# A change to a kernel

A Trainium2 kernel in raw Bass. Each change is traced through the code before it is run; then its result is given, and at the end why.

## The inputs

The reference program's inputs, by name, type and shape:

~~~text
L0_attn_hidden_states: float32 [8, 256, 512]
L0_attn_w_in: float32 [1284, 512]
L0_attn_conv_w: float32 [768, 4]
L0_attn_conv_b: float32 [768]
L0_attn_A_log: float32 [4]
L0_attn_D: float32 [4]
L0_attn_dt_bias: float32 [4]
L0_attn_w_out: float32 [512, 512]
L0_attn_ln1_w: float32 [512]
L0_attn_ln2_w: float32 [512]
L0_attn_gate_w: float32 [1792, 512]
L0_attn_up_w: float32 [1792, 512]
L0_attn_down_w: float32 [512, 1792]
L0_ffn_W_up: float32 [512, 512]
L0_ffn_gate_w: float32 [4, 512]
L0_ffn_expert_bias: float32 [4]
L0_ffn_lora_A: float32 [4, 8, 512]
L0_ffn_lora_B: float32 [4, 512, 8]
~~~

## The kernel

This version passes the check below. Parts that the changes do not touch are left out, as marked.

~~~python
from contextlib import ExitStack
import concourse.bass as bass
from concourse import mybir
F32 = mybir.dt.float32
F16 = mybir.dt.float16
BF16 = mybir.dt.bfloat16
I32 = mybir.dt.int32
ALU = mybir.AluOpType
ACT = mybir.ActivationFunctionType
AX = mybir.AxisListType
P = 128
D = 512
KB = D // P
SEQ = 256
TILES = SEQ // P
GROUPS = 8
H = 4
TAPS = 4
FBLK = 14
XBC = 6
E = 4
# ... lines 22 to 29 stand in the diff
S_LATE = S_MIX + 3 * (FBLK - EARLY)
S_LIN = 52
UNITS = S_LIN + KB
SLOTS = UNITS + SHIFT
# ... lines 34 to 51 left out
    def __init__(self, eng, sem, per, wait=None):
        self.eng, self.sem, self.per, self.wait = eng, sem, per, wait or eng.wait_ge
    def group(self, g):
        self.g, self.k = g, 0
    def __call__(self, ins, wait=True):
# ... lines 57 to 60 left out
    def close(self):
        assert self.k == self.per, (self.sem, self.k)
def build(nc, x, w_in, w_dt, w_out, w_gate, w_up, w_down, w_lin, w_gl, lora_b, cols, rows, ln_rows, out):
# ... lines 64 to 66 left out
    with ctx:
        def sb(name, shape, dt=F32):
            return ctx.enter_context(nc.sbuf_tensor(name, shape, dt))
# ... lines 70 to 72 left out
        def sem(name):
            if name not in made:
                made[name] = ctx.enter_context(nc.semaphore(name))
            return made[name]
        W = sb("weights", [P, SLOTS, 512])
        wo = sb("w_out_t", [P, KB, 512])
        Wh = W[:].bitcast(F16).rearrange("p u (s n) -> p u s n", s=2)
        dt_raw = sb("dt_raw", [P, KB, H])[:]
        dt_w = sb("dt_w", [P, 2, KB, H], F16)
        gl_w = sb("gl_w", [P, 2, KB, E + E * R], F16)
# ... lines 83 to 93 left out
        ones = sb("ones", [P, P])
# ... lines 95 to 101 stand in the diff
        h01 = sb("h01", [P, TILES, D])
        hn = sb("hn", [P, TILES, D])
        ht = sb("ht", [P, 2, KB, SEQ], F16)
        pad = sb("conv_pad", [P, XBC, TAPS - 1 + SEQ])
        xbc = sb("xbc", [P, XBC, SEQ])
        sz = sb("silu_z", [P, H, SEQ])
        tok = sb("tok", [P, 3, P])
# ... lines 109 to 111 left out
        dts = sb("dts", [P, 6, TILES, H])
        a_t = sb("a_t", [P, TILES, H])
        ra = sb("ra", [P, TILES, H, P])
        dec = sb("dec", [P, TILES, H, P])
        w0 = sb("w0", [P, H])
        tdt = hn[:].rearrange("p t (h q) -> p t h q", h=H)
        xw = hn[:, 0].rearrange("p (h q) -> p h q", h=H)
        ce = hn[:, 1].rearrange("p (h q) -> p h q", h=H)
        y = sb("y", [P, H, SEQ])
        ss = sb("sumsq", [P, 2, TILES])
        h2t = sb("h2t", [P, 2, KB, SEQ], F16)
# ... lines 123 to 128 stand in the diff
        h3t = sb("h3t", [P, 2, KB, SEQ], F16)
        gl_raw = h3t[:, 1].rearrange("p k q -> p (k q)").bitcast(F32)[:, 0:KB * (E + E * R)]\
# ... lines 131 to 148 left out
        GU = [ps("gu0"), ps("gu1")]
        ACC = [ps("acc0"), ps("acc1")]
        WA = [ps("wa0"), ps("wa1"), ps("wa2")]
        WC = ps("wc")
        T_IN, T_GATE, T_UP, T_DOWN, T_LIN = range(5)
# ... lines 154 to 169 stand in the diff
        def pieces_of(t):
# ... lines 171 to 221 stand in the diff
            return GU[0] if alone(g) and b == 1 else WC
        def u_bank(g, j):
            return ACC[j] if alone(g) else WC
        split_d, split_p, small_split = sem("split_d"), sem("split_p"), sem("small_split")
        s_piece = [sem(f"piece{n}_loaded") for n in range(len(PIECES))]
        wo_loaded = sem("wo_loaded")
        small_loaded, lora_loaded = sem("small_loaded"), sem("lora_loaded")
        x_loaded, xc_loaded, stored = sem("x_loaded"), sem("xc_loaded"), sem("stored")
        masks_made = sem("masks_made")
        def prev(g, per, k, eng, s):
            if not (isinstance(g, int) and g == 0):
# ... lines 233 to 239 stand in the diff
                step(i + 1, i, i - 1)
            step(None, GROUPS - 1, GROUPS - 2)
            step(None, None, GROUPS - 1)
        @block.sync
        def _(sp):
# ... lines 245 to 277 left out
        def _(pool):
# ... lines 279 to 282 left out
            nc.gpsimd.memset(pad[:, :, 0:TAPS - 1], 0.0).then_inc(masks_made, 1)
            nc.gpsimd.memset(c_half[:, 0:2], -0.5).then_inc(masks_made, 1)
            nc.gpsimd.memset(c_half[:, 2:4], -1.0).then_inc(masks_made, 1)
            pool.wait_ge(masks_made, 7)
            nc.gpsimd.affine_select(out=ident[:], in_=ident[:], compare_op=ALU.not_equal, fill=1.0, base=0,
                                    pattern=[[-1, P]], channel_multiplier=1).then_inc(masks_made, 1)
            nc.gpsimd.affine_select(out=tri[:], in_=tri[:], compare_op=ALU.is_ge, fill=0.0, base=0,
                                    pattern=[[1, P]], channel_multiplier=-1).then_inc(masks_made, 1)
            nc.gpsimd.affine_select(out=below[:], in_=below[:], compare_op=ALU.is_gt, fill=0.0, base=0,
                                    pattern=[[-1, P]], channel_multiplier=1).then_inc(masks_made, 1)
            pool.wait_ge(masks_made, 10)
# ... lines 294 to 315 stand in the diff
                chain(nc.gpsimd.tensor_scalar(dst, var, factor, shift, ALU.mult, ALU.add))
                nc.gpsimd.tensor_tensor(dst, dst, c_half[:, 0:TILES], ALU.pow).then_inc(ready, 1)
            def a_norm(g):
                wait_apart(sem("stats_a_ready"), g + 1)
                inv_std(chain_a, s_a[:, 1], mv_a[:, :, 1], 1.0 + EPS, EPS * EPS, sem("rstd2_a_ready"))
                inv_std(chain_a, s_a[:, 0], mv_a[:, :, 1], 1.0, EPS, sem("rstd_a_ready"))
            def a_scan_in(g):
# ... lines 323 to 329 left out
            def a_tdt(g):
                for j in range(TILES):
                    nc.gpsimd.tensor_tensor(tdt[:, j], tri[:].unsqueeze(1).broadcast_to([P, H, P]),
                                            dts[:, 4, j].unsqueeze(2).broadcast_to([P, H, P]), ALU.mult)\
                        .then_inc(sem("tdt_ready"), 1)
            def a_xd(g):
                prev(g, 2, 2, pool, sem("o_ps_ready"))
                wait_apart(sem("xbc_ready"), g * 3 + 1)
                for h in range(H):
                    nc.gpsimd.tensor_scalar(y[:, h], xbc[:, 0], rowt[:, 4 + h:5 + h], None, ALU.mult)\
                        .then_inc(sem("xd_ready"), 1)
            def a_xw(g):
# ... lines 342 to 353 stand in the diff
                inv_std(chain_a, ss[:, 1], ss[:, 0], 1.0 / D, EPS, sem("rms_ready"))
# ... lines 355 to 363 left out
            def step(a, b, c):
                if a is not None:
                    chain_a.group(a)
                if c is not None:
# ... lines 368 to 393 stand in the diff
                if a is not None:
                    a_ce(a)
# ... lines 396 to 398 left out
                if a is not None:
                    a_rms(a)
                    chain_a.close()
# ... lines 402 to 407 stand in the diff
            chain_a = Chain(eng, sem("act_a"), 2)
# ... lines 409 to 430 stand in the diff
                    prev(g, 2, 2, eng, sem("z_ps_ready"))
                    nc.scalar.activation(ht[:, 0, 2 * b:2 * b + 2].rearrange("p k s -> p (k s)"),
                                         WA[b][:], ACT.Copy).then_inc(sem("ht_hi"), 1)
            XB_BANK = [2, 0, 1]
            def a_conv(g, b):
# ... lines 436 to 440 left out
                    prev(g, 1, 1, eng, sem("ce_ready"))
                    prev(g, 4, 4, eng, sem("xd_ready"))
                for m in range(2):
                    c = 2 * b + m
                    nc.scalar.activation(xbc[:, c], src[:, m * SEQ:(m + 1) * SEQ], ACT.Identity,
                                         bias=conv_b[:, c:c + 1],
                                         scale=cw[:, c * TAPS + TAPS - 1:c * TAPS + TAPS])\
                        .then_inc(sem("tap_ready"), 1)
                nc.scalar.activation(pad[:, 2 * b:2 * b + 2, TAPS - 1:],
                                     src[:].rearrange("p (m s) -> p m s", m=2), ACT.Copy)\
                    .then_inc(sem("pad_ready"), 1)
            def a_silu(g, b):
                eng.wait_ge(sem("conv_ready"), g * XBC + 2 * b + 2)
                nc.scalar.activation(xbc[:, 2 * b:2 * b + 2], xbc[:, 2 * b:2 * b + 2], ACT.Silu)\
                    .then_inc(sem("xbc_ready"), 1)
# ... lines 456 to 462 stand in the diff
                chain_a(nc.scalar.activation(dts[:, 1], dts[:, 0], ACT.Abs))
                chain_a(nc.scalar.activation(dts[:, 2], dts[:, 1], ACT.Exp, scale=-1.0))
                nc.scalar.activation(dts[:, 3], dts[:, 2], ACT.Ln, bias=1.0).then_inc(sem("log_ready"), 1)
            def a_tok(g):
                eng.wait_ge(sem("tok_ps_ready"), g + 1)
                prev(g, 2, 2, eng, sem("y_ps_ready"))
                nc.scalar.activation(tok[:].rearrange("p m s -> p (m s)"), WA[2][:, 0:3 * P], ACT.Copy)\
                    .then_inc(sem("tok_ready"), 1)
            def a_exp(g, n):
# ... lines 472 to 485 stand in the diff
                if j == 0:
                    prev(g, 2, 2, eng, sem("h2t_ps_ready"))
                nc.scalar.activation(hn[:, j], h01[:, j], ACT.Square, accum_out=ss[:, 0, j:j + 1])\
                    .then_inc(sem("sumsq_ready"), 1)
            def a_t2(g):
                for b in range(2):
                    eng.wait_ge(sem("h2t_ps_ready"), g * 2 + b + 1)
                    prev(g, FBLK, FBLK, eng, sem("gu_ready"))
                    nc.scalar.activation(h2t[:, 0, 2 * b:2 * b + 2].rearrange("p k s -> p (k s)"),
                                         WA[1 + b][:], ACT.Copy).then_inc(sem("h2t_hi"), 1)
# ... lines 496 to 522 left out
            def c_u(g, j):
                eng.wait_ge(sem("u_ps_ready"), g * 2 + j + 1)
                nc.scalar.activation(h3[:, j], u_bank(g, j)[:], ACT.Copy, scale=inv_lin).then_inc(sem("u_ready"), 1)
# ... lines 526 to 532 left out
                    8: lambda g: c_u(g, 0), 9: lambda g: c_u(g, 1)}
# ... lines 534 to 544 stand in the diff
                    if a is not None and f in A_AT:
                        A_AT[f](a)
                    if c is not None and f in C_AT:
# ... lines 548 to 553 stand in the diff
            setup = Chain(dve, sem("dve_setup"), 0)
            setup.group(0)
# ... lines 556 to 558 left out
            chain_a = Chain(dve, sem("dve_a"), 20, wait_apart)
            chain_c = Chain(dve, sem("dve_c"), 19, wait_apart)
            def ln_row(n):
# ... lines 562 to 571 left out
            def prep_norms(n):
# ... lines 573 to 575 left out
                nc.vector.tensor_tensor_reduce(
# ... lines 577 to 580 left out
                    .then_inc(sem("gram_read"), 1)
                dve.wait_ge(sem("gram_read"), m + 1)
            def small_max(raw, col):
                m = norms[:, col:col + 1]
                setup(nc.vector.tensor_reduce(m, raw, AX.XY, ALU.max, apply_absolute_value=True))
# ... lines 586 to 594 stand in the diff
                for t in range(t0, t1):
                    nc.vector.tensor_scalar(square[:, (t - t0) * P:(t - t0 + 1) * P], ident[:], big[:, t:t + 1],
# ... lines 597 to 603 stand in the diff
                setup(nc.vector.tensor_scalar(m, m, TINY_SQ, BF_SLACK, ALU.max, ALU.mult))
                setup(nc.vector.tensor_single_scalar(m.bitcast(I32), m.bitcast(I32), 24, ALU.logical_shift_right))
                setup(nc.vector.tensor_scalar(m.bitcast(I32), m.bitcast(I32), -1, EXP_TOP, ALU.mult, ALU.add))
# ... lines 607 to 612 stand in the diff
                    setup(nc.vector.tensor_scalar(cw[:], conv_w, inv_in, None, ALU.mult))
# ... lines 614 to 620 stand in the diff
                    setup(nc.vector.tensor_scalar(up_to_act, act_scale, inv_up, None, ALU.mult))
                if c == 2:
# ... lines 623 to 634 stand in the diff
                setup(nc.vector.tensor_tensor(lora_rest, lora_raw, lora_1[:], ALU.subtract))
                setup(nc.vector.tensor_copy(lora_2[0:n], lora_rest[0:n]))
                setup(nc.vector.tensor_tensor(lora_2[0:n], lora_rest[0:n], lora_2[0:n], ALU.subtract))
                setup(nc.vector.tensor_copy(lora_2[n:2 * n], lora_raw[n:2 * n]))
# ... lines 639 to 664 stand in the diff
                chain(nc.vector.bn_aggr(mv[:, 0], st[:, 0]), wait=False)
                nc.vector.bn_aggr(mv[:, 1], st[:, 1]).then_inc(done, 1)
            def a_stats(g):
                dve.wait_ge(x_loaded, g * 16 + 16)
                prev(g, 1, 1, dve, sem("rstd_a_ready"))
                stats(chain_a, xa, stats_a, mv_a, sem("stats_a_ready"))
            def a_center(g):
# ... lines 672 to 693 left out
                                            ALU.subtract).then_inc(sem("ht_ready"), 1)
            def a_conv(g, b):
                dve.wait_ge(sem("pad_ready"), g * 3 + b + 1)
# ... lines 697 to 703 left out
                            ins.then_inc(sem("conv_ready"), 1)
# ... lines 705 to 709 left out
                        dve.wait_ge(sem("conv_part"), g * 6 + b * 2 + k + 1)
# ... lines 711 to 717 stand in the diff
                dve.wait_ge(sem("log_ready"), g + 1)
                v, e, log, t, s = dts[:, 0], dts[:, 2], dts[:, 3], dts[:, 1], dts[:, 5]
# ... lines 720 to 731 left out
            def flat(t):
                return t.rearrange("p h q -> p (h q)")
            def a_dec(g, j):
                dve.wait_ge(sem("exp_ready"), g * 3 + j + 1)
# ... lines 736 to 742 left out
            def a_att(g, j):
                dve.wait_ge(sem("att_ps_ready"), g * 2 + j + 1)
                nc.vector.tensor_tensor(flat(dec[:, j]), flat(dec[:, j]), WA[[2, 1][j]][:], ALU.mult)\
                    .then_inc(sem("attw_ready"), 1)
# ... lines 747 to 749 left out
                dve.wait_ge(sem("sz_ready"), g * 2 + 2)
# ... lines 751 to 755 left out
            def a_h1(g, j):
                dve.wait_ge(sem("o_ps_ready"), g * 2 + j + 1)
                nc.vector.tensor_tensor(h01[:, j], WA[[2, 0][j]][:], h01[:, j], ALU.add)\
                    .then_inc(sem("h1_ready"), 1)
            def a_h2(g, j):
                dve.wait_ge(sem("rms_ready"), g + 1)
                nc.vector.scalar_tensor_tensor(hn[:, j], h01[:, j], ss[:, 1, j:j + 1], lnt[:, 1],
                                               ALU.mult, ALU.mult).then_inc(sem("h2_ready"), 1)
# ... lines 764 to 856 left out
            A_AT = {1: lambda g: a_t1(g), 2: lambda g: a_conv(g, 0), 3: lambda g: (a_conv(g, 1), a_dtv(g)),
# ... lines 858 to 860 left out
                    12: lambda g: (a_h2(g, 0), a_h2(g, 1))}
            C_AT = {1: lambda g: c_x1(g), 2: lambda g: c_stats2(g), 3: lambda g: c_h3(g), 4: lambda g: c_t3(g, 0),
# ... lines 863 to 885 stand in the diff
                    if f == 0:
                        if a is not None and not (isinstance(a, int) and a == 0):
# ... lines 888 to 898 left out
                if b is not None:
# ... lines 900 to 905 stand in the diff
            def mm(dst, left, right, start, stop):
                return nc.tensor.matmul(dst, left, right, start=start, stop=stop)
            PAIRS = [(0, 0), (0, 1), (1, 0)]
            def split_product(dst, lefts, rights, start=True, stop=True):
                todo = [(lf[a], rt[b]) for lf, rt in zip(lefts, rights) for a, b in PAIRS]
                for n, (lf, rt) in enumerate(todo):
                    last = mm(dst, lf, rt, start and n == 0, stop and n == len(todo) - 1)
                return last
            def weight(u, k):
                return [Wh[:, u, s, k * P:(k + 1) * P] for s in range(2)]
            def tokens(t, k, j=None):
                q = slice(0, SEQ) if j is None else slice(j * P, j * P + P)
                return [t[:, s, k, q] for s in range(2)]
            def transposed(src, bank, b, ready):
                for k in range(2):
                    for j in range(TILES):
# ... lines 922 to 939 stand in the diff
                        last = mm(gram_bank(n)[:, (u - a) * P:(u - a + 1) * P], v, v, k == 0, k == KB - 1)
                last.then_inc(sem("gram_ready"), 1)
            def spread(c):
                t0, t1 = CHAINS[c]
                pe.wait_ge(sem("diag_ready"), t1)
                mm(WC[:, 0:(t1 - t0) * P], ones[:], square[:, 0:(t1 - t0) * P], True, True)\
                    .then_inc(sem("spread_ready"), 1)
            def a_t1(g):
# ... lines 948 to 953 left out
            def channels(g, units, bank, ready):
                for m, u in enumerate(units):
                    if isinstance(g, int) and g == 0:
                        wait_split(pe, [u])
                    last = split_product(bank[:, m * SEQ:(m + 1) * SEQ], [weight(u, k) for k in range(KB)],
                                         [tokens(ht, k) for k in range(KB)])
                last.then_inc(ready, 1)
            def a_in(g, b):
                pe.wait_ge(sem("ht_ready"), g * 2 + 2)
                if b == 0:
# ... lines 964 to 979 stand in the diff
                for n, (c, j) in enumerate([(0, 0), (0, 1), (1, 0)]):
                    last = nc.tensor.transpose(WA[2][:, n * P:(n + 1) * P], xbc[:, c, j * P:(j + 1) * P], ident[:])
                last.then_inc(sem("tok_ps_ready"), 1)
            def flat(t):
# ... lines 984 to 990 stand in the diff
                mm(WA[[0, 1, 0][n]][:], (below if n < TILES else ones)[:], flat(ra[:, min(n, 1)]), True, True)\
                    .then_inc(sem("dec_ps_ready"), 1)
            def a_att(g, j):
                if j == 0:
                    pe.wait_ge(sem("tok_ready"), g + 1)
                    pe.wait_ge(sem("xbc_ready"), g * 3 + 3)
                else:
                    pe.wait_ge(sem("exp_ready"), g * 3 + 2)
                q = slice(j * P, j * P + P)
                mm(WA[[2, 1][j]][:], xbc[:, 1, q], xbc[:, 2:6, q], True, True)\
                    .then_inc(sem("att_ps_ready"), 1)
# ... lines 1002 to 1008 stand in the diff
                    mm(WA[0][:], tok[:, 0], flat(dec[:, 0]), True, True).then_inc(sem("y_ps_ready"), 1)
                else:
                    pe.wait_ge(sem("attw_ready"), g * 2 + 2)
                    pe.wait_ge(sem("state_ready"), g + 1)
# ... lines 1013 to 1019 stand in the diff
# ... lines 1020 to 1022 left out
                for k in range(KB):
                    last = mm(bank[:], y[:, k, j * P:(j + 1) * P], wo[:, k], k == 0, k == KB - 1)
                last.then_inc(sem("o_ps_ready"), 1)
            def a_t2(g):
# ... lines 1027 to 1109 left out
            A_AT = {1: lambda g: a_t1(g), 2: lambda g: a_in(g, 0), 3: lambda g: (a_in(g, 1), a_in(g, 2), a_dt(g)),
# ... lines 1111 to 1113 left out
                    10: lambda g: a_o(g, 0), 11: lambda g: a_o(g, 1), 13: lambda g: a_t2(g)}
# ... lines 1115 to 1129 stand in the diff
                        pe.wait_ge(sem("lora_split"), 2)
# ... lines 1131 to 1136 left out
                    if c is not None and f in C_AT:
# ... lines 1138 to 1143 stand in the diff
    return f % RING
# ... lines 1145 to 1182 left out
~~~

## The check

Each version is built for the chip and then run in the instruction-level simulator with its race detector on. The run must end, and the outputs must be finite and agree with the reference within bounds. A version can fail by a data race, a semaphore race, a deadlock, NaN or inf, wrong values, a read of memory that it has not written, or a refusal by the build. The simulator fills memory that was never written with NaN and refuses most reads of bytes that still belong to an earlier tile. The race detector takes semaphore waits and drains, with what follows from them, as order. Queue order serves between TensorE's matmuls and transposes, except in the row-tile case below; on another engine it does not order a compute instruction's write after an earlier compute instruction's read, whatever the distance. It also counts as data races, when nothing orders them, two engines on one PSUM bank and 32-partition quadrant, reads included; two matmuls from different row tiles of one tiling mode into one bank and quadrant; and two Pool instructions in which different Q7 cores both read or both write the same 16 partitions, the cores being counted from each operand's start partition. A wait on an engine's compute instruction covers its earlier compute instructions. Most reads of SBUF or PSUM bytes last written under another tensor's name are refused, padding included.

## Change 1, to the kernel above

~~~diff
--- before.py
+++ after.py
@@ -22,8 +22,8 @@
 R = 8
 EPS = 1e-5
 SHIFT = 4
-EARLY = 6
-AHEAD = 2
+EARLY = 3
+AHEAD = 1
 S_GU = 10
 S_DOWN = S_GU + 2 * EARLY
 S_MIX = S_DOWN + AHEAD
@@ -95,7 +95,7 @@
         sv = sb("scale_v", [P, 5])
         iv = sb("scale_inv", [P, 5])
         big = sb("biggest", [P, 5])
-        norms = sb("norms", [P, 20])
+        norms = sb("norms", [P, 21])
         bound = sb("bound", [P, 10])
         c_half = sb("minus_half", [P, 4])
         xa = sb("xa", [P, TILES, D])
@@ -123,6 +123,8 @@
         h1b = sb("h1b", [P, TILES, D])
         sg = sb("sg", [P, 2, SEQ])
         act = sb("act", [P, 4, 2, SEQ], F16)
+        first_xw, first_ce = [act[:, 2 * m:2 * m + 2].rearrange("p r s q -> p (r s q)").bitcast(F32)
+                              .rearrange("p (h q) -> p h q", h=H) for m in range(2)]
         mlp = W[:, UNITS:UNITS + TILES]
         x1 = W[:, UNITS + TILES:SLOTS]
         h3 = sb("h3", [P, TILES, D])
@@ -154,16 +156,16 @@
         inv_in, inv_gate, inv_up, inv_down_w, inv_lin = [iv[:, t:t + 1] for t in range(5)]
         inv_dt, inv_gl = inv_in, inv_lin
         CHAINS = [(T_IN, T_GATE), (T_GATE, T_DOWN), (T_DOWN, T_LIN + 1)]
-        NORM_COLS = [(0, 6), (6, 10), (10, 14), (14, 18), (18, 20)]
-        DT_COL, GL_COL = 5, 19
+        NORM_COLS = [(0, 6), (6, 10), (10, 14), (14, 19), (19, 21)]
+        DT_COL, GL_COL = 5, 20
         act_scale = bound[:, 0:1]
         up_to_act = bound[:, 1:2]
         inv_down = bound[:, 2:3]
         ln_scale = bound[:, 4:6]
-        FS = [(0, 4), (4, EARLY), (EARLY, 10), (10, FBLK)]
+        FS = [(0, EARLY), (EARLY, 7), (7, 11), (11, FBLK)]
         PIECES = [(T_IN, a, a + 2) for a in range(0, 10, 2)]
         PIECES += [(t, a, b) for a, b in FS for t in (T_GATE, T_UP)]
-        PIECES += [(T_DOWN, a, b) for a, b in ((0, AHEAD), (AHEAD, 6), (6, 10), (10, FBLK))]
+        PIECES += [(T_DOWN, a, b) for a, b in ((0, AHEAD), (AHEAD, 5), (5, 9), (9, 12), (12, FBLK))]
         PIECES += [(T_LIN, 0, KB)]
         SOURCE = {T_IN: w_in, T_GATE: w_gate, T_UP: w_up, T_DOWN: w_down, T_LIN: w_lin}
         SLOT = {T_IN: lambda u: u, T_GATE: s_gate, T_UP: s_up, T_DOWN: s_down, T_LIN: lambda k: S_LIN + k}
@@ -171,51 +173,42 @@
             return [n for n, p in enumerate(PIECES) if p[0] == t]
         def raw_of(n):
             t, a, b = PIECES[n]
-            first, step = SLOT[t](a) + SHIFT, SLOT[t](a + 1) - SLOT[t](a)
+            first, step = SLOT[t](a) + SHIFT, SLOT[t](a + 1) - SLOT[t](a) if b > a + 1 else 1
             return W[:, first:first + step * (b - a - 1) + 1:step]
         def norm_col(n):
             t = PIECES[n][0]
             return NORM_COLS[t][0] + pieces_of(t).index(n)
-        in_order = {}
-        def at(step, f, *jobs):
-            in_order.setdefault((step, f), []).extend(jobs)
-        def grams(t, *ns):
-            return [("gram", t, pieces_of(t)[n]) for n in ns]
-        def split(t, *us):
-            return ("split", t, [SLOT[t](u) for u in us])
-        at(0, 0, *grams(T_IN, 0, 1, 2))
-        at(0, 2, *grams(T_IN, 3, 4), ("diag", 0, None), ("scale", 0, None), split(T_IN, 0, 1, 2, 3, 4, 5))
-        at(0, 3, ("small", T_IN, None), split(T_IN, 6, 7, 8, 9))
-        at(0, 4, *grams(T_GATE, 0), *grams(T_UP, 0), *grams(T_GATE, 1), *grams(T_UP, 1))
-        at(0, 5, *grams(T_GATE, 2), *grams(T_UP, 2))
-        at(0, 6, *grams(T_GATE, 3), *grams(T_UP, 3), ("diag", 1, None), ("scale", 1, None))
-        for f in range(EARLY):
-            at(0, 6 + f, split(T_GATE, f), split(T_UP, f))
-        at(0, 11, *grams(T_DOWN, 0, 1, 2))
-        at(0, 12, *grams(T_DOWN, 3), *grams(T_LIN, 0), ("diag", 2, None))
-        at(0, 13, ("scale", 2, None), split(T_DOWN, 0, 1))
-        for f in range(FBLK - EARLY):
-            at(1, f, split(T_GATE, f + EARLY), split(T_UP, f + EARLY), split(T_DOWN, f + AHEAD))
-        at(1, 8, split(T_DOWN, 10, 11))
-        at(1, 9, split(T_DOWN, 12, 13))
-        at(1, 10, split(T_LIN, 0, 1))
-        at(1, 11, split(T_LIN, 2, 3))
-        at(1, 12, ("small", T_LIN, None))
-        at(1, 13, ("lora", None, None))
-        order = [u for key in sorted(in_order) for kind, _, us in in_order[key] if kind == "split" for u in us]
-        assert order == list(range(UNITS))
-        path = {u: "p" if 6 <= u < S_GU or u >= S_GU and u % 3 == 2 else "d" for u in order}
+        IN, GATE, UP, DOWN, LIN = [pieces_of(t) for t in range(5)]
+        def slots(t, *us):
+            return [SLOT[t](u) for u in us]
+        later = {f: [(T_GATE, slots(T_GATE, f + EARLY)), (T_UP, slots(T_UP, f + EARLY)),
+                     (T_DOWN, slots(T_DOWN, f + AHEAD))] for f in range(FBLK - EARLY)}
+        later[11] = [(T_DOWN, slots(T_DOWN, 12, 13))]
+        later[12] = [(T_LIN, slots(T_LIN, 0, 1, 2, 3))]
+        order = list(range(UNITS))
+        path = {u: "p" if 6 <= u < S_GU or u in slots(T_UP, *range(1, FBLK)) else "d" for u in order}
+        by_pool = [u for u in order if path[u] == "p"]
         rank = {u: sum(path[v] == path[u] for v in order[:u]) for u in order}
-        gram_order = [n for key in sorted(in_order) for kind, _, n in in_order[key] if kind == "gram"]
-        assert sorted(gram_order) == list(range(len(PIECES)))
+        gram_order = IN + [n for m in range(4) for n in (GATE[m], UP[m])] + DOWN + LIN
         chain_of = {t: c for c, (a, b) in enumerate(CHAINS) for t in range(a, b)}
+        matrix_of = {SLOT[t](u): t for t, a, b in PIECES for u in range(a, b)}
         def wait_split(eng, units):
             for p, s in (("d", split_d), ("p", split_p)):
                 n = max([rank[u] + 1 for u in units if path[u] == p], default=0)
                 if n:
                     eng.wait_ge(s, n)
         def gram_bank(n):
-            return (GU + ACC)[gram_order.index(n) % 4]
+            return ACC[gram_order.index(n) % 2]
+        def head(g):
+            return isinstance(g, int) and g == 0
+        def z_bank(g, b):
+            return GU[b] if head(g) else WA[b]
+        def dt_bank(g):
+            return WC if head(g) else WA[2]
+        def xw_of(g):
+            return first_xw if head(g) else xw
+        def ce_of(g):
+            return first_ce if head(g) else ce
         def alone(g):
             return isinstance(g, int) and g == GROUPS - 1
         def h3t_bank(g, b):
@@ -233,7 +226,6 @@
                 eng.wait_ge(s, g * per - per + k)
         block = ctx.enter_context(nc.Block())
         def steps(eng, step):
-            step(0, None, None)
             step(1, 0, None)
             step(2, 1, 0)
             with eng.Fori(2, GROUPS - 1) as i:
@@ -294,22 +286,20 @@
             def wait_apart(s, value):
                 pool.wait_ge(s, value)
                 pool.sem_inc(sem("pool_waited"), 1)
-            def prepare(step, f):
-                for kind, t, what in in_order.get((step, f), []):
-                    units = [u for u in what if path[u] == "p"] if kind == "split" else []
-                    def lo(u):
-                        pool.wait_ge(sem("hi_done"), u + 1)
-                        nc.gpsimd.tensor_tensor(Wh[:, u, 1], W[:, u + SHIFT], Wh[:, u, 0], ALU.subtract)\
-                            .then_inc(split_p, 1)
-                    for m, u in enumerate(units):
-                        if m == 0:
-                            pool.wait_ge(sem("scale_ready"), chain_of[t] + 1)
-                        nc.gpsimd.tensor_scalar(W[:, u + SHIFT], W[:, u + SHIFT], sv[:, t:t + 1], None, ALU.mult)\
-                            .then_inc(sem("scaled_p"), 1)
-                        if m:
-                            lo(units[m - 1])
-                    if units:
-                        lo(units[-1])
+            def scaled(u):
+                t = matrix_of[u]
+                pool.wait_ge(sem("scale_ready"), chain_of[t] + 1)
+                nc.gpsimd.tensor_scalar(W[:, u + SHIFT], W[:, u + SHIFT], sv[:, t:t + 1], None, ALU.mult)\
+                    .then_inc(sem("scaled_p"), 1)
+            def rest(u):
+                pool.wait_ge(sem("hi_done"), u + 1)
+                nc.gpsimd.tensor_tensor(Wh[:, u, 1], W[:, u + SHIFT], Wh[:, u, 0], ALU.subtract)\
+                    .then_inc(split_p, 1)
+            def prepare(*fs):
+                for u in [u for f in fs for _, us in later.get(f, []) for u in us if path[u] == "p"]:
+                    if rank[u] + 1 < len(by_pool):
+                        scaled(by_pool[rank[u] + 1])
+                    rest(u)
             chain_a = Chain(pool, sem("pool_a"), 3, wait_apart)
             chain_c = Chain(pool, sem("pool_c"), 3, wait_apart)
             def inv_std(chain, dst, var, factor, shift, ready):
@@ -342,12 +332,12 @@
                 pool.wait_ge(sem("w0_ready"), g + 1)
                 pool.wait_ge(sem("tok_ready"), g + 1)
                 prev(g, 2, 2, pool, sem("y_ps_ready"))
-                nc.gpsimd.tensor_tensor(xw[:], tok[:, 0].unsqueeze(1).broadcast_to([P, H, P]),
+                nc.gpsimd.tensor_tensor(xw_of(g), tok[:, 0].unsqueeze(1).broadcast_to([P, H, P]),
                                         w0[:].unsqueeze(2).broadcast_to([P, H, P]), ALU.mult)\
                     .then_inc(sem("xw_ready"), 1)
             def a_ce(g):
                 pool.wait_ge(sem("exp_ready"), g * 3 + 3)
-                nc.gpsimd.tensor_tensor(ce[:], ce[:], xbc[:, 2:6, P:SEQ], ALU.mult)\
+                nc.gpsimd.tensor_tensor(ce_of(g), ce_of(g), xbc[:, 2:6, P:SEQ], ALU.mult)\
                     .then_inc(sem("ce_ready"), 1)
             def a_rms(g):
                 wait_apart(sem("sumsq_ready"), g * 2 + 2)
@@ -368,26 +358,22 @@
                     chain_c.group(c)
                 if a is not None:
                     a_norm(a)
-                if isinstance(a, int) and a == 0:
-                    prepare(0, 0)
                 if c is not None:
                     norm_c(c, 1, 1.0)
                     norm_c(c, 2, ACT_SCALE)
                 if b is not None:
                     b_copy(b)
                 def prepare_at(*blocks):
-                    for f in blocks if isinstance(a, int) and a <= 1 else []:
-                        prepare(a, f)
-                if isinstance(a, int) and a == 1:
-                    prepare(1, 0)
-                prepare_at(1, 2, 3)
+                    if isinstance(a, int) and a == 1:
+                        prepare(*blocks)
+                prepare_at(0, 1, 2)
                 if a is not None:
                     a_xd(a)
-                prepare_at(4, 5)
+                prepare_at(3, 4)
                 if a is not None:
                     a_scan_in(a)
                     a_tdt(a)
-                prepare_at(6, 7)
+                prepare_at(5, 6, 7)
                 if a is not None:
                     a_xw(a)
                 prepare_at(8)
@@ -402,6 +388,31 @@
                 prepare_at(12, 13)
                 if c is not None:
                     chain_c.close()
+            def first():
+                chain_a.group(0)
+                a_norm(0)
+                scaled(6)
+                scaled(7)
+                rest(6)
+                scaled(8)
+                rest(7)
+                scaled(9)
+                rest(8)
+                rest(9)
+                a_scan_in(0)
+                a_tdt(0)
+                a_xd(0)
+                a_xw(0)
+                a_ce(0)
+                a_rms(0)
+                chain_a.close()
+                u1, u2 = slots(T_UP, 1, 2)
+                scaled(u1)
+                scaled(u2)
+                rest(u1)
+                scaled(by_pool[rank[u2] + 1])
+                rest(u2)
+            first()
             steps(pool, step)
         @block.scalar
         def _(eng):
@@ -409,22 +420,27 @@
             def prep_a():
                 eng.wait_ge(small_loaded, 64)
                 nc.scalar.activation(neg_a[:], rowt[:, 0:4], ACT.Exp).then_inc(sem("exp_a_log"), 1)
-            def prepare(step, f):
-                for kind, t, what in in_order.get((step, f), []):
-                    if kind == "small":
-                        raw, w = (dt_raw, dt_w) if t == T_IN else (gl_raw, gl_w)
-                        eng.wait_ge(sem("small_scaled"), 1 + (t == T_LIN))
-                        nc.scalar.activation(w[:, 0], raw, ACT.Copy).then_inc(sem("small_hi"), 1)
-                    for u in what if kind == "split" else []:
-                        if u >= SHIFT:
-                            wait_split(eng, [u - SHIFT])
-                        if path[u] == "p":
-                            eng.wait_ge(sem("scaled_p"), rank[u] + 1)
-                            nc.scalar.activation(Wh[:, u, 0], W[:, u + SHIFT], ACT.Copy).then_inc(sem("hi_done"), 1)
-                        else:
-                            eng.wait_ge(sem("scale_ready"), chain_of[t] + 1)
-                            nc.scalar.activation(Wh[:, u, 0], W[:, u + SHIFT], ACT.Copy, scale=sv[:, t:t + 1])\
-                                .then_inc(sem("hi_done"), 1)
+            def small_hi(t):
+                raw, w = (dt_raw, dt_w) if t == T_IN else (gl_raw, gl_w)
+                eng.wait_ge(sem("small_scaled"), 1 + (t == T_LIN))
+                nc.scalar.activation(w[:, 0], raw, ACT.Copy).then_inc(sem("small_hi"), 1)
+            def upper_halves(units):
+                for u in units:
+                    t = matrix_of[u]
+                    if u >= SHIFT:
+                        wait_split(eng, [u - SHIFT])
+                    if path[u] == "p":
+                        eng.wait_ge(sem("scaled_p"), rank[u] + 1)
+                        nc.scalar.activation(Wh[:, u, 0], W[:, u + SHIFT], ACT.Copy).then_inc(sem("hi_done"), 1)
+                    else:
+                        eng.wait_ge(sem("scale_ready"), chain_of[t] + 1)
+                        nc.scalar.activation(Wh[:, u, 0], W[:, u + SHIFT], ACT.Copy, scale=sv[:, t:t + 1])\
+                            .then_inc(sem("hi_done"), 1)
+            def prepare(f):
+                for t, units in later.get(f, []):
+                    upper_halves(units)
+                if f == 12:
+                    small_hi(T_LIN)
             def a_t1(g):
                 for b in range(2):
                     eng.wait_ge(sem("ht_ps_ready"), g * 2 + b + 1)
@@ -456,7 +472,7 @@
             def a_z(g, b):
                 eng.wait_ge(sem("z_ps_ready"), g * 2 + b + 1)
                 prev(g, 2, 2, eng, sem("y_ready"))
-                nc.scalar.activation(sz[:, 2 * b:2 * b + 2], WA[b][:].rearrange("p (m s) -> p m s", m=2),
+                nc.scalar.activation(sz[:, 2 * b:2 * b + 2], z_bank(g, b)[:].rearrange("p (m s) -> p m s", m=2),
                                      ACT.Silu, scale=inv_in).then_inc(sem("sz_ready"), 1)
             def a_dt(g):
                 eng.wait_ge(sem("dtv_ready"), g + 1)
@@ -472,14 +488,14 @@
                 eng.wait_ge(sem("dec_ps_ready"), g * 3 + n + 1)
                 if n == 0:
                     prev(g, 2, 2, eng, sem("y_ps_ready"))
-                if n == 2:
+                if n == 2 and not head(g):
                     eng.wait_ge(sem("decdt_ready"), g * 2 + 2)
-                dst = dec[:, n] if n < TILES else ce[:]
+                dst = dec[:, n] if n < TILES else ce_of(g)
                 nc.scalar.activation(dst.rearrange("p h q -> p (h q)"), WA[[0, 1, 0][n]][:], ACT.Exp)\
                     .then_inc(sem("exp_ready"), 1)
             def a_state(g):
                 eng.wait_ge(sem("st_ps_ready"), g + 1)
-                nc.scalar.activation(xw[:].rearrange("p h q -> p (h q)"), WA[2][:], ACT.Copy)\
+                nc.scalar.activation(xw_of(g).rearrange("p h q -> p (h q)"), WA[2][:], ACT.Copy)\
                     .then_inc(sem("state_ready"), 1)
             def a_sumsq(g, j):
                 eng.wait_ge(sem("h1_ready"), g * 2 + j + 1)
@@ -534,11 +550,9 @@
             def step(a, b, c):
                 if a is not None:
                     chain_a.group(a)
-                if isinstance(a, int) and a == 0:
-                    prep_a()
                 for f in range(FBLK):
-                    if isinstance(a, int) and a <= 1:
-                        prepare(a, f)
+                    if isinstance(a, int) and a == 1:
+                        prepare(f)
                     if b is not None:
                         b_silu(b, f)
                         b_hi(b, f)
@@ -548,6 +562,34 @@
                         C_AT[f](c)
                 if a is not None:
                     chain_a.close()
+            def first():
+                chain_a.group(0)
+                prep_a()
+                a_t1(0)
+                small_hi(T_IN)
+                upper_halves(range(0, 9))
+                a_conv(0, 0)
+                upper_halves([9])
+                a_dt(0)
+                a_silu(0, 0)
+                a_conv(0, 1)
+                a_conv(0, 2)
+                a_tok(0)
+                a_exp(0, 0)
+                a_exp(0, 1)
+                a_exp(0, 2)
+                a_silu(0, 1)
+                a_silu(0, 2)
+                a_z(0, 0)
+                a_z(0, 1)
+                a_state(0)
+                a_sumsq(0, 0)
+                a_sumsq(0, 1)
+                upper_halves(range(S_GU, S_GU + 3))
+                a_t2(0)
+                upper_halves(range(S_GU + 3, S_MIX))
+                chain_a.close()
+            first()
             steps(eng, step)
         @block.vector
         def _(dve):
@@ -586,9 +628,6 @@
                 setup(nc.vector.tensor_tensor(m, m, m, ALU.mult))
             def prep_diag(c):
                 t0, t1 = CHAINS[c]
-                if c == 2:
-                    dve.wait_ge(lora_loaded, 32)
-                    small_max(gl_raw, GL_COL)
                 for t in range(t0, t1):
                     a, b = NORM_COLS[t]
                     setup(nc.vector.tensor_reduce(big[:, t:t + 1], norms[:, a:b], AX.X, ALU.max))
@@ -597,7 +636,7 @@
                                             None, ALU.mult).then_inc(sem("diag_ready"), 1)
             def prep_scale(c):
                 t0, t1 = CHAINS[c]
-                m, s, r = big[:, t0:t1], sv[:, t0:t1], iv[:, t0:t1]
+                m, s = big[:, t0:t1], sv[:, t0:t1]
                 dve.wait_ge(sem("spread_ready"), c + 1)
                 setup(nc.vector.tensor_reduce(m, WC[:, 0:(t1 - t0) * P].rearrange("p (t n) -> p t n", n=P),
                                               AX.X, ALU.max))
@@ -607,6 +646,9 @@
                 nc.vector.tensor_single_scalar(s.bitcast(I32), m.bitcast(I32), 23, ALU.logical_shift_left)\
                     .then_inc(sem("scale_ready"), 1)
                 dve.wait_ge(sem("scale_ready"), c + 1)
+            def prep_inverse(c):
+                t0, t1 = CHAINS[c]
+                s, r = sv[:, t0:t1], iv[:, t0:t1]
                 setup(nc.vector.reciprocal(r, s))
                 if c == 0:
                     setup(nc.vector.tensor_scalar(r, r, inv_ln[0], None, ALU.mult))
@@ -614,7 +656,6 @@
                     dve.wait_ge(sem("exp_a_log"), 1)
                     setup(nc.vector.tensor_scalar(neg_a[:], neg_a[:], -1.0, None, ALU.mult))
                 if c == 1:
-                    ln_row(1)
                     setup(nc.vector.tensor_scalar(r, r, inv_ln[1], None, ALU.mult))
                     setup(nc.vector.tensor_scalar(act_scale, inv_gate, inv_up, 2.0 ** 45, ALU.mult, ALU.mult))
                     setup(nc.vector.reciprocal(act_scale, act_scale))
@@ -623,12 +664,14 @@
                     setup(nc.vector.tensor_scalar(inv_lin, inv_lin, 1.0 / ACT_SCALE, None, ALU.mult))
                     setup(nc.vector.reciprocal(inv_down, act_scale))
                     setup(nc.vector.tensor_scalar(inv_down, inv_down, inv_down_w, None, ALU.mult))
-            def prep_small(t):
+            def prep_small(t, part):
                 raw, w, n = (dt_raw, dt_w, 0) if t == T_IN else (gl_raw, gl_w, 1)
-                nc.vector.tensor_scalar(raw, raw, sv[:, t:t + 1], None, ALU.mult)\
-                    .then_inc(sem("small_scaled"), 1)
-                dve.wait_ge(sem("small_hi"), 1 + n)
-                nc.vector.tensor_tensor(w[:, 1], raw, w[:, 0], ALU.subtract).then_inc(small_split, 1)
+                if part == 0:
+                    nc.vector.tensor_scalar(raw, raw, sv[:, t:t + 1], None, ALU.mult)\
+                        .then_inc(sem("small_scaled"), 1)
+                else:
+                    dve.wait_ge(sem("small_hi"), 1 + n)
+                    nc.vector.tensor_tensor(w[:, 1], raw, w[:, 0], ALU.subtract).then_inc(small_split, 1)
             def prep_lora():
                 n = E * R
                 setup(nc.vector.tensor_copy(lora_1[:], lora_raw))
@@ -639,26 +682,21 @@
                 for m in (1, 3):
                     nc.vector.tensor_copy(lora_1[m * n:(m + 1) * n], lora_rest[m * n:(m + 1) * n])\
                         .then_inc(sem("lora_split"), 1)
-            def prep_split(t, units):
+            def lower_halves(units):
                 for u in units:
+                    t = matrix_of[u]
                     if path[u] == "d":
                         dve.wait_ge(sem("hi_done"), u + 1)
                         nc.vector.scalar_tensor_tensor(Wh[:, u, 1], W[:, u + SHIFT], sv[:, t:t + 1], Wh[:, u, 0],
                                                        ALU.mult, ALU.subtract).then_inc(split_d, 1)
-            def prepare(step, f):
-                for kind, t, what in in_order.get((step, f), []):
-                    if kind == "gram":
-                        prep_norms(what)
-                    elif kind == "diag":
-                        prep_diag(t)
-                    elif kind == "scale":
-                        prep_scale(t)
-                    elif kind == "small":
-                        prep_small(t)
-                    elif kind == "lora":
-                        prep_lora()
-                    else:
-                        prep_split(t, what)
+            def prepare(f):
+                for t, units in later.get(f, []):
+                    lower_halves(units)
+                if f == 12:
+                    prep_small(T_LIN, 0)
+                    prep_small(T_LIN, 1)
+                if f == 13:
+                    prep_lora()
             def stats(chain, src, st, mv, done):
                 for j in range(TILES):
                     chain(nc.vector.bn_stats(st[:, j], src[:, j]), wait=j == TILES - 1)
@@ -711,7 +749,7 @@
             def a_dtv(g):
                 dve.wait_ge(sem("dt_ps_ready"), g + 1)
                 nc.vector.scalar_tensor_tensor(
-                    dts[:, 0], WA[2][:, 0:TILES * H].rearrange("p (t h) -> p t h", h=H), inv_dt,
+                    dts[:, 0], dt_bank(g)[:, 0:TILES * H].rearrange("p (t h) -> p t h", h=H), inv_dt,
                     rowt[:, 8:12].unsqueeze(1).broadcast_to([P, TILES, H]), ALU.mult, ALU.add)\
                     .then_inc(sem("dtv_ready"), 1)
             def a_dt(g):
@@ -863,23 +901,14 @@
                     5: lambda g: c_t3(g, 1), 6: lambda g: c_route(g), 9: lambda g: c_stats3(g),
                     10: lambda g: c_out(g)}
             def step(a, b, c):
-                if isinstance(a, int) and a == 0:
-                    dve.wait_ge(masks_made, 10)
-                    chain_a.group(0)
-                    a_stats(0)
-                    dve.wait_ge(small_loaded, 64)
-                    ln_row(0)
-                    a_center(0)
-                    a_norm(0)
-                    small_max(dt_raw, DT_COL)
                 if c is not None:
                     chain_c.group(c)
                 if a is not None and not (isinstance(a, int) and a == 0):
                     chain_a.group(a)
                     a_stats(a)
                 for f in range(FBLK):
-                    if isinstance(a, int) and a <= 1:
-                        prepare(a, f)
+                    if isinstance(a, int) and a == 1:
+                        prepare(f)
                     if b is not None:
                         b_prod(b, f)
                         b_lo(b, f)
@@ -900,6 +929,62 @@
                     b_mlp(b)
                 if c is not None:
                     chain_c.close()
+            def norms_of(*ns):
+                for n in ns:
+                    prep_norms(n)
+            def first():
+                dve.wait_ge(masks_made, 10)
+                chain_a.group(0)
+                a_stats(0)
+                dve.wait_ge(small_loaded, 64)
+                ln_row(0)
+                a_center(0)
+                a_norm(0)
+                small_max(dt_raw, DT_COL)
+                norms_of(*IN[0:3])
+                a_t1(0)
+                norms_of(*IN[3:])
+                prep_diag(0)
+                prep_scale(0)
+                prep_small(T_IN, 0)
+                prep_inverse(0)
+                prep_small(T_IN, 1)
+                lower_halves(range(0, 6))
+                a_dtv(0)
+                a_conv(0, 0)
+                a_dt(0)
+                a_conv(0, 1)
+                a_conv(0, 2)
+                norms_of(GATE[0], UP[0])
+                a_dec(0, 0)
+                a_dec(0, 1)
+                a_att(0, 0)
+                a_att(0, 1)
+                norms_of(GATE[1], UP[1])
+                a_y(0, 0)
+                a_h0(0)
+                a_y(0, 1)
+                norms_of(GATE[2], UP[2])
+                ln_row(1)
+                a_h1(0, 0)
+                norms_of(GATE[3], UP[3])
+                prep_diag(1)
+                a_h1(0, 1)
+                prep_scale(1)
+                dve.wait_ge(lora_loaded, 32)
+                small_max(gl_raw, GL_COL)
+                norms_of(*DOWN, *LIN)
+                lower_halves(range(S_GU, S_GU + 3))
+                a_h2(0, 0)
+                a_h2(0, 1)
+                prep_diag(2)
+                prep_inverse(1)
+                a_t2(0)
+                prep_scale(2)
+                prep_inverse(2)
+                lower_halves(range(S_GU + 3, S_MIX))
+                chain_a.close()
+            first()
             steps(dve, step)
         @block.tensor
         def _(pe):
@@ -922,18 +1007,12 @@
                         last = nc.tensor.transpose(bank[:, k * SEQ + j * P:k * SEQ + (j + 1) * P],
                                                    src[:, j, (2 * b + k) * P:(2 * b + k + 1) * P], ident[:])
                 last.then_inc(ready, 1)
-            def prepare(step, f):
-                for kind, t, n in in_order.get((step, f), []):
-                    if kind == "gram":
-                        gram(n)
-                    if kind == "diag":
-                        spread(t)
             def gram(n):
                 t, a, b = PIECES[n]
                 m = gram_order.index(n)
                 pe.wait_ge(s_piece[n], 16)
-                if m >= 4:
-                    pe.wait_ge(sem("gram_read"), m - 3)
+                if m >= 2:
+                    pe.wait_ge(sem("gram_read"), m - 1)
                 for u in range(a, b):
                     for k in range(KB):
                         v = upper(W[:, SLOT[t](u) + SHIFT])[:, k * P:(k + 1) * P]
@@ -964,16 +1043,19 @@
                     prev(g, 2, 2, pe, sem("h2t_ready"))
                 channels(g, (2 * b, 2 * b + 1), WA[[2, 0, 1][b]], sem("xbc_ps_ready"))
             def a_dt(g):
-                pe.wait_ge(sem("pad_ready"), g * 3 + 1)
-                if isinstance(g, int) and g == 0:
+                if head(g):
+                    pe.wait_ge(sem("ht_ready"), 2)
                     pe.wait_ge(small_split, 1)
-                for j in range(TILES):
-                    last = split_product(WA[2][:, j * H:(j + 1) * H], [tokens(ht, k, j) for k in range(KB)],
+                else:
+                    pe.wait_ge(sem("pad_ready"), g * 3 + 1)
+                for j in range(TILES):
+                    last = split_product(dt_bank(g)[:, j * H:(j + 1) * H], [tokens(ht, k, j) for k in range(KB)],
                                          [[dt_w[:, s, k] for s in range(2)] for k in range(KB)])
                 last.then_inc(sem("dt_ps_ready"), 1)
             def a_z(g, b):
-                pe.wait_ge(sem("pad_ready"), g * 3 + 2 + b)
-                channels(g, (6 + 2 * b, 7 + 2 * b), WA[b], sem("z_ps_ready"))
+                if not head(g):
+                    pe.wait_ge(sem("pad_ready"), g * 3 + 2 + b)
+                channels(g, (6 + 2 * b, 7 + 2 * b), z_bank(g, b), sem("z_ps_ready"))
             def a_tok(g):
                 pe.wait_ge(sem("xbc_ready"), g * 3 + 1)
                 pe.wait_ge(sem("dtv_ready"), g + 1)
@@ -984,7 +1066,10 @@
                 return t.rearrange("p h q -> p (h q)")
             def a_dec(g, n):
                 if n < TILES:
-                    pe.wait_ge(sem("sz_ready"), g * 2 + n + 1)
+                    if head(g):
+                        pe.wait_ge(sem("pad_ready"), 2 + n)
+                    else:
+                        pe.wait_ge(sem("sz_ready"), g * 2 + n + 1)
                     pe.wait_ge(sem("ra_ready"), g * 2 + n + 1)
                 else:
                     pe.wait_ge(sem("exp_ready"), g * 3 + 1)
@@ -1002,7 +1087,7 @@
             def a_state(g):
                 pe.wait_ge(sem("attw_ready"), g * 2 + 1)
                 pe.wait_ge(sem("xw_ready"), g + 1)
-                mm(WA[2][:], tok[:, 2], flat(xw[:]), True, True).then_inc(sem("st_ps_ready"), 1)
+                mm(WA[2][:], tok[:, 2], flat(xw_of(g)), True, True).then_inc(sem("st_ps_ready"), 1)
             def a_y(g, j):
                 if j == 0:
                     pe.wait_ge(sem("exp_ready"), g * 3 + 3)
@@ -1013,7 +1098,7 @@
                     pe.wait_ge(sem("ce_ready"), g + 1)
                     mm(WA[1][:], tok[:, 1], flat(dec[:, 1]), True, False)
                     for h in range(H):
-                        last = mm(WA[1][:, h * P:(h + 1) * P], xw[:, h], ce[:, h], False, h == H - 1)
+                        last = mm(WA[1][:, h * P:(h + 1) * P], xw_of(g)[:, h], ce_of(g)[:, h], False, h == H - 1)
                     last.then_inc(sem("y_ps_ready"), 1)
             def a_o(g, j):
                 pe.wait_ge(sem("y_ready"), g * 2 + j + 1)
@@ -1115,15 +1200,9 @@
             C_AT = {4: lambda g: c_t3(g, 0), 5: lambda g: c_t3(g, 1), 6: lambda g: c_logits(g),
                     7: lambda g: c_zt(g), 8: lambda g: c_u(g, 0), 9: lambda g: c_u(g, 1)}
             def step(a, b, c):
-                if isinstance(a, int) and a == 0:
-                    pe.wait_ge(masks_made, 10)
                 for f in range(FBLK):
-                    if isinstance(a, int) and a <= 1:
-                        prepare(a, f)
                     if isinstance(b, int) and b == 0 and f == 0:
                         pe.wait_ge(sem("gram_read"), len(PIECES))
-                    if isinstance(a, int) and a == 0 and f == 10:
-                        pe.wait_ge(wo_loaded, 16)
                     if isinstance(c, int) and c == 0 and f == 4:
                         wait_split(pe, range(S_LIN, UNITS))
                         pe.wait_ge(small_split, 2)
@@ -1138,6 +1217,42 @@
                         C_AT[f](c)
                 if b is not None:
                     b_down(b, FBLK - 1)
+            def grams(*ns):
+                for n in ns:
+                    gram(n)
+            def first():
+                pe.wait_ge(masks_made, 10)
+                grams(*IN[0:3])
+                a_t1(0)
+                grams(*IN[3:])
+                spread(0)
+                a_dt(0)
+                a_in(0, 0)
+                a_in(0, 1)
+                a_in(0, 2)
+                grams(GATE[0], UP[0])
+                a_z(0, 0)
+                a_tok(0)
+                a_dec(0, 0)
+                a_dec(0, 1)
+                a_dec(0, 2)
+                a_z(0, 1)
+                a_att(0, 0)
+                a_att(0, 1)
+                grams(GATE[1], UP[1])
+                a_y(0, 0)
+                a_state(0)
+                grams(GATE[2], UP[2])
+                a_y(0, 1)
+                pe.wait_ge(wo_loaded, 16)
+                a_o(0, 0)
+                grams(GATE[3], UP[3])
+                spread(1)
+                a_o(0, 1)
+                grams(*DOWN, *LIN)
+                a_t2(0)
+                spread(2)
+            first()
             steps(pe, step)
 RING = 4
 def slot(f):
~~~

### Trace

1. Hunks in order.
 - Constants: `EARLY = 3`, `AHEAD = 1`, giving S_DOWN 16, S_MIX 17, S_LATE 50.
 - `norms` gains a column, and `first_xw`/`first_ce` become F32 views of `act`.
 - `FS`, `PIECES`, `NORM_COLS` and `raw_of` change. `in_order` gives way to `later`, `order`, `path`, `matrix_of`. Grams use only ACC.
 - `head(g)` picks `z_bank` (GU), `dt_bank` (WC), `xw_of`, `ce_of`. `step(0, None, None)` is dropped.
 - Pool: `scaled`/`rest`, and `first()` with its own order.
 - ACT: `upper_halves`, the decdt wait skipped for group 0, and `first()`.
 - DVE: `prep_inverse`, the two-part `prep_small`, and `first()`.
 - PE: gram waits for two banks, waits changed in `a_dt`, `a_z`, `a_dec`, and `first()`.

2. Slots. `later` covers f 0..10: gate and up 3..13, down 1..11; then down 12, 13 and the four T_LIN units. S_LATE = 17 + 33 = 50, so down 12 and 13 fit in 50 and 51, just below S_LIN = 52. Pieces total 5 + 8 + 5 + 1 = 19. Columns are 5 + dt, 4, 4, 5, 1 + gl = 21, equal to the new width. The one-unit piece (0,1) of T_DOWN takes step 1, because the conditional binds to the second tuple element. The bodies of `s_gate` and `s_down` are left out; the pieces nowhere straddle the early/late boundary at 3, 1 or 12. Closed.

3. Grams with two banks. `if m >= 2: pe.wait_ge(sem("gram_read"), m - 1)`: m = 2 needs read 1, m = 9 (GATE[2]) needs read 8, m = 18 needs read 17. DVE's `norms_of` order is IN, GATE/UP pairs, DOWN, LIN, the same as `gram_order`. At m = 9 the eighth read is GATE[1], which DVE does after `a_att(0, 1)`; PE issued that matmul before. At m = 11 read 10 is GATE[2], after `a_y(0, 1)`, whose matmul also precedes. No cycle here.

4. Weight splitting in `first`. Pool: `scaled(6)`, `scaled(7)`, `rest(6)` and so on. ACT at u = 6 waits `scaled_p` 1 and split of unit 2; at u = 9 scaled_p 4. `rest(6)` waits hi_done 7, which ACT supplies without needing `rest(6)`. Unit 10 waits split of unit 6. Later, units 13 and 15 are Pool's, and `scaled(by_pool[rank[u2] + 1])` is unit 18, the first that step 1's `prepare` finishes. Each `scaled` occurs once. Closed.

5. WC for dt: could `a_dt(0)` overwrite the spread that DVE is reducing? `pe.wait_ge(small_split, 1)` is raised by `prep_small(T_IN, 1)`, after `prep_scale(0)` on DVE, so the read is covered. `spread(1)` writes WC after `diag_ready` 3, behind `a_dtv`. GU has no gram user now, so z in GU meets nothing.

6. PE `a_dec(0, n)` now waits `pad_ready` 2 + n instead of `sz_ready`. XB_BANK is [2, 0, 1], so WA[0] and WA[1] were last read by conv 1 and conv 2, whose final reads raise pad_ready 2 and 3. Closed. `a_tok` in WA[2] waits `xbc_ready` 1, behind ACT's conv 0.

7. `act` views. `act[:, 0:2]` is 2*2*256 F16 = 1024 elements, or 512 F32 = 4 x 128. The tensor name stays `act`. The skipped `decdt_ready` wait guarded `ce` over tdt in `hn`; for group 0 the exp output is in `act`, so nothing is overwritten. `a_sumsq` writes `hn` after `h1_ready`, which DVE raises after `a_dec` on its queue, and a wait on it covers the tdt reads. Closed.

8. ACT's order in `first`, with the waits of its consumers:
 `a_tok(0)`, `a_exp(0, 0)`, `a_exp(0, 1)`, `a_exp(0, 2)`, `a_silu(0, 1)`, `a_silu(0, 2)`.
 `a_silu` writes `xbc[:, 2 * b:2 * b + 2]` and raises `xbc_ready`; b = 1 and 2 write channels 2..5, in place over the convolution. The printed xbc readers:
 - PE `a_tok`: channels 0 and 1, waits xbc_ready 1. Covered.
 - PE `a_att(0, 0)`: channels 1 and 2:6, waits xbc_ready 3. Covered.
 - Pool `a_xd`: channel 0, waits xbc_ready 1. Covered.
 - Pool `a_ce`: `pool.wait_ge(sem("exp_ready"), g * 3 + 3)`, then `nc.gpsimd.tensor_tensor(ce_of(g), ce_of(g), xbc[:, 2:6, P:SEQ], ALU.mult)`.

9. Does exp_ready 3 imply that channels 2..5 are finished? It is raised by `a_exp(0, 2)`, which ACT now issues before both `a_silu(0, 1)` and `a_silu(0, 2)`. A wait covers the earlier ACT instructions, and these two are later. At that value xbc_ready may still be 1.

10. Does another Pool wait close it? Pool runs `a_scan_in`, `a_tdt`, `a_xd`, `a_xw`, `a_ce`.
 - `a_scan_in` feeds `ra` to `a_dec` on PE, whose output feeds the exps, so it cannot wait for something behind those exps without a cycle.
 - `a_xd` asks only xbc_ready 1.
 - `a_xw` waits `tok_ready` (raised before the exps) and `w0_ready`. The `prev` wait is void for group 0.
 - The producer of `w0_ready` is left out. In DVE's `first` the available places are `a_dt` and `a_dec`; the printed wait in `a_dec` is exp_ready j + 1, at most 2. The printed `a_att` body does not raise it, and `a_y(0, 0)` is too late to be its natural place. No printed line carries xbc_ready 3 to Pool.

11. Consequence. The Trainium skill's architecture page has engines running independently, ordered only by semaphores. ACT's silu write to xbc channels 2..5 and Pool's read of columns P..255 of the same channels are unordered. Pool may read pre-silu or half-written data, which could also spoil values; the detector flags the pair whatever the timing. PE's `a_y(0, 1)` waiting for `ce_ready` comes after the fact and repairs nothing.

12. Remaining places. DVE `prep_inverse(1)` follows `ln_row(1)` and precedes the first B step. ACT's unit 16 waits scale_ready 3, and DVE reaches `prep_scale(2)` after `a_t2(0)`, whose ACT half comes before unit 13; no cycle. The lower-half waits run in the order of `hi_done`. `wo_loaded` is still awaited before `a_o`.

13. Forecast: banks, slot arithmetic and the interleaved queues appear sound. The fault met first is the moved silu pair: `a_ce(0)` relied on exp_ready to stand for the silus, and the new ACT order removes that. A data race on `xbc` between ACT and Pool is expected in group 0, with the left-out `w0_ready` producer as the only doubt.

Verdict before the run: it fails with a data race (chance of passing: 9 in 100).

### Result

The version failed with a data race.

~~~text
RaceCondition: Single-core race (core 0)
READ(xbc) without proper synchronization with prior op WRITE(xbc) which is Activation instruction #32, but this READ is only synchronized with Activation instructions through #31.
Prior Instruction I-557 : ACT Activation wait:S[conv_ready]>=4 out=[dt.float32@xbc_set+512:[[1536, 128], [1, 512]]] in=[dt.float32@xbc_set+512:[[1536, 128], [1, 512]], 0, 1, 0] func=ActivationFunctionType.Silu  update:S[xbc_ready]++1
Current Instruction I-201 :  PL TensorTensor wait:S[exp_ready]>=3 out=[dt.float32@act_set+512:[[1024, 128], [1, 512]]] in=[dt.float32@act_set+512:[[1024, 128], [1, 512]], dt.float32@xbc_set+640:[[1536, 128], [256, 4], [1, 128]]] op=AluOpType.mult  update:S[ce_ready]++1
~~~

## Trying a fix

Steps 8 to 11 found this fault. I-557 is `a_silu(0, 1)`, Activation instruction #32, waiting for `conv_ready` 4. I-201 is Pool's `a_ce(0)`, whose `exp_ready` 3 reaches only #31, `a_exp(0, 2)`. It reads channels 2 to 5, so the repair must supply `xbc_ready` 3, which covers both silus.

~~~diff
--- before.py
+++ after.py
@@ -337,4 +337,5 @@
                     .then_inc(sem("xw_ready"), 1)
             def a_ce(g):
+                pool.wait_ge(sem("xbc_ready"), g * 3 + 3)
                 pool.wait_ge(sem("exp_ready"), g * 3 + 3)
                 nc.gpsimd.tensor_tensor(ce_of(g), ce_of(g), xbc[:, 2:6, P:SEQ], ALU.mult)\
~~~

`xbc_ready` 3 is raised by `a_silu(0, 2)`, so it covers both writes that `a_ce` reads. Neither silu needs `ce_ready`, and PE's `a_att(0, 0)` already awaits the same count, so no cycle arises. All increments come from ACT in order, so the count is sound. The new queue order stays as written. The remaining risk is a second fault in the large rearrangement, especially one involving a left-out wait. Chance of passing: 73 in 100.

The patched version failed with a data race.

~~~text
RaceCondition: Single-core race (core 0)
READ(dec) without proper synchronization with prior op WRITE(dec) which is DVE instruction #84, but this READ is only synchronized with DVE instructions through #80.
Prior Instruction I-1553 : DVE TensorTensor wait:S[att_ps_ready]>=1 out=[dt.float32@dec_set:[[1024, 128], [1, 512]]] in=[dt.float32@dec_set:[[1024, 128], [1, 512]], dt.float32@wa2_set:[[512, 128], [1, 512]]] op=AluOpType.mult  update:S[attw_ready]++1
Current Instruction I-3228 :  PE Matmult wait:S[exp_ready]>=3 out=[dt.float32@wa0_set:[[512, 128], [1, 512]]] in=[dt.float32@dec_set:[[1024, 128], [1, 512]], dt.float32@tok_set:[[384, 128], [1, 128]]] start_tensor_calc=True stop_tensor_calc=True tile_size=(128, 128) tile_position=(0, 0)  update:S[y_ps_ready]++1
~~~

### A second try, on top of the first

The first fault is gone, and another that it hid now shows. I-3228 is PE's `a_y(0, 0)`, which reads `dec[:, 0]` behind `exp_ready` 3. I-1553 is DVE's `a_att(0, 0)`, instruction #84, which multiplies `dec[:, 0]` by WA[2] in place and raises `attw_ready` to 1. The read is ordered only after DVE #80, since the exps do not wait for that product. PE's only wait for `attw_ready` 1 stands in `a_state`, and the change's `first()` puts `a_y(0, 0)` before `a_state(0)`. The old table likely had `a_state` first. The repair must supply `attw_ready` 1 before this matmul. Placed in `a_y` itself, the wait keeps the new order. The j = 1 branch already waits for `attw_ready` 2.

~~~diff
--- before.py
+++ after.py
@@ -1092,4 +1092,5 @@
             def a_y(g, j):
                 if j == 0:
+                    pe.wait_ge(sem("attw_ready"), g * 2 + 1)
                     pe.wait_ge(sem("exp_ready"), g * 3 + 3)
                     mm(WA[0][:], tok[:, 0], flat(dec[:, 0]), True, True).then_inc(sem("y_ps_ready"), 1)
~~~

PE issues both attention matmuls before `a_y(0, 0)`, and DVE runs `a_att(0, 0)` before it needs any later gram or y result, so the added wait cannot close a cycle. `attw_ready` rises only on DVE, in order, so the count is sound. In later groups the same count is due from the same product. The main risk is a third fault behind this one, such as a left-out wait of the y product or the late splits that leaned on the old order. Chance of passing: 70 in 100.

The patched version passed the check.

The pass confirms that both waits together suffice in the simulator, with no deadlock; the patched version was not run on a chip. The patch cures both races. In group 0 it gives up two overlaps: `a_ce(0)` with the two silus, and the first y matmul with `a_att(0, 0)`. Whether later groups needed either wait rests on left-out tables, and that `a_state` formerly came first is a guess at one.

## Why change 1 failed

By the check's rule a wait on an engine's compute instruction covers its earlier compute instructions, not later ones. What ordered the silus before `a_ce` ahead of the change is not printed; ACT's order of calls is among the left-out lines.

The second race follows the same rule. In `first()` the matmul on `dec[:, 0]` comes after `exp_ready` 3, and DVE multiplies `dec[:, 0]` after the exp that wrote it, in an instruction that no exp waits for. The grams between `a_att(0, 1)` and `a_y(0, 0)` need only `gram_read` 6 and 7. DVE's reads for these come before `a_dec(0, 0)`, so they bring no later DVE order to PE. What protected this pair in the passing kernel is left out.

A chip would be exposed too: the Trainium skill's architecture page says engines synchronize only through semaphores and unsynchronized access is a real hazard. The chip was not run.

The trace in hindsight. Steps 8 and 9 decided it and hold. The forecast is false in "the interleaved queues appear sound": the second run showed PE's `a_y(0, 0)` reading `dec[:, 0]` with no wait for DVE's product. Step 7 looked at the skipped `decdt_ready` wait for `hn` but not at `dec`. Step 10 guessed where `w0_ready` is raised; the first message settles that no Pool wait carried the silu. Step 4's units 13, 15 and 18 rest on the left-out `s_up` body. The patched version adds one wait for each of the two races.

To carry over. When a prologue gets its own instruction order, recheck each wait that stands in for other instructions, on the producing engine or on another: those now issued after the increment, or no longer awaited earlier in the consumer's queue, are not covered unless another wait orders them.
